# A change to a kernel

A Trainium2 kernel in Tile for eight cores. Each change is traced through the code before it is run; then its result is given, and at the end why.

## The inputs

From the reference program:

~~~python
kernel_name = 'mk_prb_d2_jaxref_r8_cee307'
~~~

The reference program's inputs, by name, type and shape, before any split over the cores:

~~~text
L0_attn_x: bfloat16 [8, 512, 128]
L0_attn_W_DKV: bfloat16 [128, 32]
L0_attn_W_UK: bfloat16 [32, 128]
L0_attn_W_UV: bfloat16 [32, 128]
L0_attn_W_UQ: bfloat16 [128, 128]
L0_attn_W_O: bfloat16 [128, 128]
L0_ffn_w_gate: bfloat16 [352, 128]
L0_ffn_w_up: bfloat16 [352, 128]
L0_ffn_w_down: bfloat16 [128, 352]
L1_attn_qkv_w: bfloat16 [384, 128]
L1_attn_qkv_b: bfloat16 [384]
L1_attn_out_w: bfloat16 [128, 128]
L1_attn_out_b: bfloat16 [128]
L1_attn_decay_alpha: bfloat16 [16]
L1_ffn_Wg: bfloat16 [128, 32]
L1_ffn_W1: bfloat16 [32, 128, 128]
L1_ffn_b1: bfloat16 [32, 128]
L1_ffn_W2: bfloat16 [32, 128, 128]
L1_ffn_b2: bfloat16 [32, 128]
~~~

## The kernel

This version passes the check below.

~~~python
import numpy as np
import ml_dtypes
import concourse.bass as bass
from concourse import mybir
F = mybir.ActivationFunctionType
A = mybir.AluOpType
X = mybir.AxisListType.X
E = mybir.EngineType
BF = mybir.dt.bfloat16
F16 = mybir.dt.float16
F32 = mybir.dt.float32
U16 = mybir.dt.uint16
U32 = mybir.dt.uint32
I32 = mybir.dt.int32
BOUND0 = 64.0
BOUND1 = 30.0
def input_shard_spec():
    ax8 = ("core_a", "core_b", "hbm")
    return {"L0_attn_x": (ax8, None, None), "L0_ffn_w_gate": (ax8, None), "L0_ffn_w_up": (ax8, None), "L0_ffn_w_down": (ax8, None)}
def kernel(tc, ins, outs):
    nc = tc.nc
    V, S, G, T = nc.vector, nc.scalar, nc.gpsimd, nc.tensor
    ISQ = float(1.0 / np.sqrt(8.0))
    p = np.arange(128)
    bf = ml_dtypes.bfloat16
    c_id = nc.inline_tensor(np.eye(128).astype(np.float16), name="c_id")
    cb_np = np.zeros((128, 400), np.float32)
    cb_np[:, 0:128] = np.eye(128)
    cb_np[:, 128:256] = np.where(p[:, None] > p[None, :], -30000.0, 0.0)
    cb_np[:, 256:272] = p[:, None] // 8 == np.arange(16)[None, :]
    cb_np[:, 272:400] = 1.0
    c_cb = nc.inline_tensor(cb_np.astype(bf), name="c_cb")
    misc = np.zeros((128, 96), np.float32)
    for j in range(4):
        misc[:, j] = p // 8 % 4 == j
    misc[:, 4] = -p
    misc[:, 5] = -(128 - p)
    for d in (1, 2, 3):
        misc[:, 5 + d] = -(128 * d - p)
        misc[:, 8 + d] = -(p + 128 * (d - 1))
    misc[:, 12:16] = -0.5
    misc[:, 16:48] = np.arange(32)[None, :]
    misc[:, 48:64] = 1.0
    misc[:, 64:80] = p[:, None] // 8 == np.arange(16)[None, :]
    c_misc = nc.inline_tensor(misc, name="c_misc")
    c_dist = nc.inline_tensor(np.abs(p[:, None] - p[None, :]).astype(np.float32), name="c_dist")
    qi = p[:, None, None] + 128 * np.arange(4)[None, :, None]
    ki = np.arange(512)[None, None, :]
    c_mask4 = nc.inline_tensor(np.where(ki > qi, -1e30, 0.0).astype(np.float32), name="c_mask4")
    c_dist4 = nc.inline_tensor(np.abs(ki - qi).astype(np.float32), name="c_dist4")
    with (
        tc.sbuf_pool(name="cst", bufs=1) as cst,
        tc.sbuf_pool(name="wk", bufs=2) as wk,
        tc.sbuf_pool(name="wk1", bufs=1) as wk1,
        tc.sbuf_pool(name="pp", bufs=4) as pp,
        tc.sbuf_pool(name="pP", bufs=6) as pP,
        tc.psum_pool(name="psS", bufs=2) as psS,
        tc.psum_pool(name="psC", bufs=1) as psC,
        tc.psum_pool(name="psM", bufs=3) as psM,
        tc.tile_pool(name="dr", bufs=1, space=bass.MemoryType.DRAM) as dr,
    ):
        def ct(shape, dt, name):
            return cst.tile(shape, dt, name=name)
        def mm(shape, dt=F32):
            return psM.tile(shape, dt, name="mm", tag="mm")
        def load(dst, src, eng=None):
            (eng or nc.sync).dma_start(out=dst, in_=src)
        def sload(dst, src):
            nc.scalar.dma_start(out=dst, in_=src)
        nhalf = ct([128, 4], F32, "nhalf")
        x = ct([128, 4, 128], BF, "x")
        abc = ct([128, 16], BF, "abc")
        ident = ct([128, 128], F16, "ident")
        wgu = ct([88, 128], BF, "wgu")
        wdn = ct([16, 352], BF, "wdn")
        wdkv = ct([128, 32], BF, "wdkv")
        wuq = ct([128, 128], BF, "wuq")
        wukv = ct([32, 2, 128], BF, "wukv")
        ms = ct([128, 96], F32, "ms")
        cb = ct([128, 400], BF, "cb")
        dist = ct([128, 128], F32, "dist")
        wo = ct([128, 128], BF, "wo")
        qkvw = ct([128, 3, 128], BF, "qkvw")
        qkb = ct([128, 2], BF, "qkb")
        vb = ct([128, 128], BF, "vb")
        outw = ct([128, 128], BF, "outw")
        outb = ct([128, 128], BF, "outb")
        wg = ct([128, 32], BF, "wg")
        b2 = ct([32, 128], BF, "b2")
        w1 = ct([128, 32, 128], BF, "w1")
        w2 = ct([128, 32, 128], BF, "w2")
        dum = ct([1, 1], F32, "dum")
        hg = ct([128, 4, 32, 128], BF, "hg")
        w1h = w1[:].bitcast(F16)
        load(x[:], ins["L0_attn_x"][0].rearrange("(n p) d -> p n d", p=128))
        sload(abc[:], ins["L1_attn_decay_alpha"][None, :].to_broadcast([128, 16]))
        load(cb[:], c_cb[:, :])
        sload(dist[:], c_dist[:, :])
        load(wdkv[:], ins["L0_attn_W_DKV"][:, :])
        load(wukv[:, 0], ins["L0_attn_W_UK"][:, :])
        load(wukv[:, 1], ins["L0_attn_W_UV"][:, :])
        load(ident[:], c_id[:, :])
        load(wgu[0:44], ins["L0_ffn_w_gate"][:, :])
        load(wgu[44:88], ins["L0_ffn_w_up"][:, :])
        load(wdn[:], ins["L0_ffn_w_down"][:, :])
        load(wuq[:], ins["L0_attn_W_UQ"][:, :])
        load(ms[:], c_misc[:, :])
        load(wo[:], ins["L0_attn_W_O"][:, :])
        load(qkvw[:], ins["L1_attn_qkv_w"].rearrange("(t o) i -> o t i", o=128))
        load(outb[:], ins["L1_attn_out_b"][None, :].to_broadcast([128, 128]))
        load(qkb[:], ins["L1_attn_qkv_b"][0:256].rearrange("(t o) -> o t", o=128))
        load(vb[:], ins["L1_attn_qkv_b"][256:384][None, :].to_broadcast([128, 128]))
        load(outw[:], ins["L1_attn_out_w"][:, :])
        load(wg[:], ins["L1_ffn_Wg"][:, :])
        load(b2[:], ins["L1_ffn_b2"][:, :])
        for i in range(4):
            load(w1[0:127, 8 * i:8 * i + 8], ins["L1_ffn_W1"][8 * i:8 * i + 8, 0:127].rearrange("e d h -> d e h"))
        load(w1[127:128], ins["L1_ffn_b1"][:, :].rearrange("(o e) h -> o e h", o=1))
        V.memset(hg[:, 0], 0.0)
        for i in range(2):
            load(hg[0:127, 0, 16 * i:16 * i + 16], ins["L1_ffn_W1"][16 * i:16 * i + 16, 127:128].rearrange("e o h -> o e h").to_broadcast([127, 16, 128]))
        for i in range(4):
            load(w2[:, 8 * i:8 * i + 8], ins["L1_ffn_W2"][8 * i:8 * i + 8].rearrange("e h d -> h e d"))
        identb, neg, hsel, one_b = cb[:, 0:128], cb[:, 128:256], cb[:, 256:272], cb[0:16, 272:400]
        def layernorm_stats(src, n, name):
            st = wk.tile([128, n, 6], F32, name=name + "st")
            mv = wk.tile([128, n, 2], F32, name=name + "mv")
            for i in range(n):
                V.bn_stats(out=st[:, i], in_=src(i))
            for i in range(n):
                V.bn_aggr(out=mv[:, i], in_=st[:, i])
            rs = wk.tile([128, n], F32, name=name + "rs")
            G.tensor_scalar(out=rs[:], in0=mv[:, :, 1], scalar1=1e-5, scalar2=1.0, op0=A.add, op1=A.mult)
            G.tensor_tensor(out=rs[:], in0=rs[:], in1=nhalf[:, 0:n], op=A.pow)
            return mv, rs
        def guard(qf_, kT_, bound, tag, nm, fill=lambda: None):
            mx2 = wk.tile([16, 2], F32, name="gm" + tag)
            sqs = []
            for t, src in ((0, qf_), (1, kT_)):
                sq = wk.tile([128, 512], BF, name="sq")
                V.tensor_tensor(out=sq[:], in0=src[:], in1=src[:], op=A.mult)
                ph_ = mm([16, 512])
                T.matmul(ph_[:], hsel, sq[:], start=True, stop=True)
                sqs.append(ph_)
            fill()
            for t in range(2):
                V.tensor_reduce(out=mx2[:, t:t + 1], in_=sqs[t][:], axis=X, op=A.max)
            fl = wk.tile([16, 1], BF, name="gf" + tag)
            V.tensor_scalar(out=fl[:], in0=mx2[:, 0:1], scalar1=mx2[:, 1:2], scalar2=bound * abs(bound), op0=A.mult, op1=A.is_gt)
            pf = mm([128, 1])
            T.matmul(pf[:], one_b, fl[:], start=True, stop=True)
            ok = ct([128, 1], F32, "ok" + tag)
            V.tensor_scalar(out=ok[:], in0=pf[:], scalar1=0.5, scalar2=None, op0=A.is_lt)
            mcols = ms[:, 0:4] if nm == 4 else ms[:, 64:80]
            mko = ct([128, nm], F32, "mko" + tag)
            V.tensor_scalar(out=mko[:], in0=mcols, scalar1=ok[:, 0:1], scalar2=None, op0=A.mult)
            bad = ct([1, 1], I32, "bad" + tag)
            V.tensor_scalar(out=bad[:], in0=ok[0:1], scalar1=0.5, scalar2=None, op0=A.is_lt)
            return ok, bad, mko
        def ctx_T(cxr, src, ok=None):
            ctn = wk.tile([128, 16, 8], F16, name="ctn")
            if ok is None:
                V.tensor_tensor(out=ctn[:], in0=src, in1=cxr.unsqueeze(2).to_broadcast([128, 16, 8]), op=A.mult)
            else:
                V.scalar_tensor_tensor(out=ctn[:], in0=src, scalar=ok, in1=cxr.unsqueeze(2).to_broadcast([128, 16, 8]),
                                       op0=A.mult, op1=A.mult)
            pt = mm([128, 128], F16)
            T.transpose(pt[:], ctn[:].rearrange("p h d -> p (h d)"), ident[:])
            cT_ = pp.tile([128, 128], F16, name="ctxT")
            V.tensor_copy(cT_[:], pt[:])
            return cT_
        def safe_attention(bad, q_, k_, v_of, bias4, coef, wo_, res):
            rv = nc.values_load(bad[:], min_val=0, max_val=1, skip_runtime_bounds_check_because="0/1 flag")
            with tc.If(rv > 0):
                with tc.For_i(0, 4, 1) as qb:
                    qs = bass.ds(qb * 128, 128)
                    bt = wk1.tile([128, 512], F32, name="sbias")
                    load(bt[:], bias4[:, bass.ds(qb, 1)].rearrange("p o k -> p (o k)"))
                    cx = psC.tile([128, 16, 9], F32, name="cx", tag="cx")
                    for h in range(16):
                        r = slice(32 * (h // 4), 32 * (h // 4) + 32)
                        q1 = wk1.tile([128, 128], F16, name="sq1")
                        V.tensor_scalar(out=q1[r], in0=q_[r, qs], scalar1=ms[r, h % 4:h % 4 + 1], scalar2=None, op0=A.mult)
                        ps = psS.tile([128, 512], F32, name="s", tag="s")
                        T.matmul(ps[:], q1[r], k_[r], start=True, stop=True)
                        sc = wk1.tile([128, 512], F32, name="ssc")
                        V.scalar_tensor_tensor(out=sc[:], in0=bt[:], scalar=coef(h), in1=ps[:], op0=A.mult, op1=A.add)
                        m_ = wk1.tile([128, 1], F32, name="sm")
                        V.tensor_reduce(out=m_[:], in_=sc[:], axis=X, op=A.max)
                        V.tensor_scalar(out=m_[:], in0=m_[:], scalar1=-1.0, scalar2=None, op0=A.mult)
                        P = wk1.tile([128, 512], F16, name="sP")
                        S.activation(P[:], sc[:], F.Exp, bias=m_[:, 0:1])
                        pt = mm([128, 4, 128], F16)
                        for kb in range(4):
                            T.transpose(pt[:, kb], P[:, 128 * kb:128 * kb + 128], ident[:])
                        PT = wk1.tile([128, 4, 128], F16, name="sPT")
                        V.tensor_copy(PT[:], pt[:])
                        for kb in range(4):
                            T.matmul(cx[:, h], PT[:, kb], v_of(kb, h), start=h == 0 and kb == 0, stop=h == 15 and kb == 3, skip_group_check=True)
                    rc = wk1.tile([128, 16], F32, name="rc")
                    V.reciprocal(out=rc[:], in_=cx[:, :, 8])
                    cT_ = ctx_T(rc[:], cx[:, :, 0:8])
                    acc = mm([128, 128])
                    T.matmul(acc[:], cT_[:], wo_, start=True, stop=True)
                    rv_ = res[:, bass.ds(qb, 1)].rearrange("p o d -> p (o d)")
                    V.tensor_tensor(out=rv_, in0=acc[:], in1=rv_, op=A.add)
        def qstats(nat, P, n, nb, tag, pre=1.0, tie=False, wp=None):
            wp = wp or wk1
            am = wp.tile([P, n, nb], F32, name="am" + tag)
            V.tensor_reduce(out=am[:], in_=nat, axis=X, op=A.max, apply_absolute_value=True)
            sc = wp.tile([P, n, nb], F32, name="sc" + tag)
            V.tensor_scalar(out=sc[:], in0=am[:], scalar1=pre / 6.0, scalar2=1e-12, op0=A.mult, op1=A.max)
            r = wp.tile([P, n, nb], F32, name="r" + tag)
            V.tensor_scalar(out=r[:], in0=sc[:], scalar1=(1.0 + 2.0 ** -22 if tie else 1.0) / pre, scalar2=None, op0=A.mult)
            sh = wp.tile([P, n, nb], F16, name="sh" + tag)
            V.tensor_copy(sh[:], sc[:])
            V.reciprocal(out=r[:], in_=r[:])
            return r, sh
        def qscale(src, st, P, n, nb, tag, f32=True, tt=None, wp=None):
            wp = wp or wk1
            xs = wp.tile([P, n, 16, nb], F32 if f32 else F16, name="xs" + tag)
            (tt or V).tensor_tensor(out=xs[:], in0=src, in1=st[0][:].unsqueeze(2).to_broadcast([P, n, 16, nb]), op=A.mult)
            return xs
        def qexp(xs, P, n, nb, tag, f32=True, wp=None):
            wp = wp or wk1
            D_, I_, M_, C_ = (F32, I32, 0x7F800000, 1.5 * 2.0 ** 22) if f32 else (F16, U16, 0x7C00, 768.0)
            e = wp.tile([P, n, 16, nb], D_, name="e" + tag)
            V.tensor_scalar(out=e[:].bitcast(I_), in0=xs[:].bitcast(I_), scalar1=M_, scalar2=None, op0=A.bitwise_and)
            V.tensor_scalar(out=e[:], in0=e[:], scalar1=1.0, scalar2=C_, op0=A.max, op1=A.mult)
            return e
        def qround(xs, e, st, P, n, nb, out, tt=None):
            tt = tt or V
            tt.tensor_tensor(out=xs[:], in0=xs[:], in1=e[:], op=A.add)
            tt.tensor_tensor(out=xs[:], in0=xs[:], in1=e[:], op=A.subtract)
            tt.tensor_tensor(out=out, in0=xs[:], in1=st[1][:].unsqueeze(2).to_broadcast([P, n, 16, nb]), op=A.mult)
        CH = ((0, 128), (128, 128), (256, 96))
        x1 = ct([128, 4, 128], F32, "x1")
        x1b = ct([128, 4, 128], F32, "x1b")
        xr = ct([128, 4, 128], F32, "xr")
        va = ct([128, 4, 16, 9], F16, "va")
        va1 = ct([128, 4, 16, 9], F32, "va1")
        qm = ct([128, 16, 512], F16, "qm")
        kT = ct([128, 512], F16, "kT")
        qf = ct([128, 512], F16, "qf")
        minew = ct([128, 136], F16, "minew")
        everyw = ct([128, 8, 136], F16, "everyw")
        xqT = ct([128, 512], F16, "xqT")
        dtab = ct([128, 16, 128], BF, "dtab")
        tab = ct([128, 8, 16], F32, "tab")
        al = ct([128, 16], F32, "al")
        nal = ct([128, 16], F32, "nal")
        targ = ct([128, 8, 16], F32, "targ")
        ax = ct([128, 16], F32, "ax")
        def attn0(qb, cx=None, part=slice(None)):
            first = cx is None
            if first:
                cx = psC.tile([128, 16, 9], F32, name="cx", tag="cx")
            units = [(kb, gp) for kb in range(qb, -1, -1) for gp in range(2)]
            for kb, gp in units[part]:
                ps = psS.tile([128, 2, 4, 128], F32, name="s", tag="s")
                for gi in range(2):
                    g = 2 * gp + gi
                    r = slice(32 * g, 32 * g + 32)
                    T.matmul(ps[:, gi], kT[r, 128 * kb:128 * kb + 128], qm[r, 0:4, 128 * qb:128 * qb + 128], start=True, stop=True)
                P = pP.tile([128, 2, 4, 128], BF, name="P", tag="P")
                S.activation(P[:], ps[:], F.Exp)
                if kb == qb:
                    G.affine_select(out=P[:], in_=P[:], pattern=[[0, 2], [0, 4], [1, 128]], compare_op=A.is_ge, fill=0.0, base=0, channel_multiplier=-1)
                for gi in range(2):
                    for j in range(4):
                        h = 4 * (2 * gp + gi) + j
                        T.matmul(cx[:, h], P[:, gi, j], va[:, kb, h], start=first, stop=(kb, gp, gi, j) == (0, 1, 1, 3), skip_group_check=True)
                        first = False
            return cx
        hh2 = {}
        def ffn_gate(i):
            if i % 2 == 0:
                hh2[0] = wk.tile([128, 2, 16, 22], F32, name="hh")
            pg = mm([128, 22, 16])
            T.matmul(pg[:].rearrange("p b j -> p (b j)"), xqT[:, 128 * i:128 * i + 128], everyw[:, :, 0:44], start=True, stop=True)
            pu = mm([128, 22, 16])
            T.matmul(pu[:].rearrange("p b j -> p (b j)"), xqT[:, 128 * i:128 * i + 128], everyw[:, :, 44:88], start=True, stop=True)
            th = wk.tile([128, 22, 16], F32, name="th")
            S.activation(th[:], pg[:], F.Tanh, scale=0.5)
            return hh2[0], th, pg, pu
        def ffn_h(i, g_):
            hh, th, pg, pu = g_
            h1 = wk.tile([128, 22, 16], F32, name="h1")
            V.scalar_tensor_tensor(out=h1[:], in0=th[:], scalar=1.0, in1=pg[:], op0=A.add, op1=A.mult)
            V.tensor_tensor(out=hh[:, i % 2].rearrange("p j b -> p b j"), in0=h1[:], in1=pu[:], op=A.mult)
        def ffn_quant(hh):
            hq = wk.tile([128, 2, 16, 22], F16, name="hq")
            st = qstats(hh[:].rearrange("p n j b -> p n b j"), 128, 2, 22, "h", pre=0.5, wp=wk)
            xs = qscale(hh[:], st, 128, 2, 22, "h", f32=False, wp=wk)
            qround(xs, qexp(xs, 128, 2, 22, "h", f32=False, wp=wk), st, 128, 2, 22, hq[:])
            return hq
        def ffn_hT(hq):
            res = []
            for k_ in range(2):
                hf = hq[:, k_].rearrange("p j b -> p (j b)")
                pt = mm([128, 3, 128], F16)
                for c, (o, w) in enumerate(CH):
                    T.transpose(pt[0:w, c], hf[:, o:o + w], ident[:])
                hT = pp.tile([128, 3, 128], F16, name="hT", tag="hT")
                V.tensor_copy(hT[:, 0:2], pt[:, 0:2])
                V.tensor_copy(hT[0:96, 2], pt[0:96, 2])
                res.append(hT)
            return res
        def out0(i, cx, _):
            rc = wk.tile([128, 16], F32, name="rc")
            V.reciprocal(out=rc[:], in_=cx[:, :, 8])
            cT_ = ctx_T(rc[:], cx[:, :, 0:8], ok0[:, 0:1])
            return cT_
        def x1_of(i, cT_, hT):
            acc = mm([128, 128])
            for c, (o, w) in enumerate(CH):
                T.matmul(acc[:], hT[0:w, c], everyw[0:w, :, 88 + 16 * c:104 + 16 * c], start=c == 0, stop=False)
            T.matmul(acc[:], cT_[:], wo[:], start=False, stop=True)
            V.tensor_tensor(out=x1[:, i], in0=acc[:], in1=xr[:, i], op=A.add)
            G.tensor_tensor(out=x1b[:, i], in0=x1[:, i], in1=outb[:], op=A.add)
        xn2T = ct([128, 512], F16, "xn2T")
        def ln2_stats(i0):
            return layernorm_stats(lambda i: x1[:, i0 + i], 2, "l1")
        xnm = ct([128, 512], F16, "xnm")
        xnr = ct([128, 4, 128], F16, "xnr")
        def ln2_apply(i0, mr):
            xs_ = []
            for k_ in range(2):
                i = i0 + k_
                V.tensor_scalar(out=xnr[:, i, 0:127], in0=x1[:, i, 0:127], scalar1=mr[0][:, k_, 0:1], scalar2=mr[1][:, k_:k_ + 1], op0=A.subtract, op1=A.mult)
                xn2 = wk.tile([128, 128], F16, name="xn2")
                V.tensor_scalar(out=xn2[:], in0=x1[:, i], scalar1=mr[0][:, k_, 0:1], scalar2=mr[1][:, k_:k_ + 1], op0=A.subtract, op1=A.mult)
                xs_.append(xn2)
            pt = mm([128, 2, 2, 128], F16)
            for k_ in range(2):
                T.transpose(pt[:, 0, k_], xnr[:, i0 + k_], ident[:])
            for k_ in range(2):
                T.transpose(pt[:, 1, k_], xs_[k_][:], ident[:])
            V.tensor_copy(xnm[:, 128 * i0:128 * i0 + 256], pt[:, 0].rearrange("p a b -> p (a b)"))
            V.tensor_copy(xn2T[:, 128 * i0:128 * i0 + 256], pt[:, 1].rearrange("p a b -> p (a b)"))
        def moe1(i):
            for e8 in range(4):
                ph = psS.tile([128, 2, 4, 128], F32, name="s", tag="s")
                for gi in range(2):
                    e0 = 8 * e8 + 4 * gi
                    for k_ in range(4):
                        T.matmul(ph[:, gi, k_], w1h[:, e0 + k_], xnm[:, 128 * i:128 * i + 128], start=k_ == 0, stop=k_ == 3, skip_group_check=True)
                S.activation(hg[:, i, 8 * e8:8 * e8 + 8].rearrange("p (a b) t -> p a b t", a=2), ph[:], F.Gelu)
        wqkvT = ct([128, 3, 128], BF, "wqkvT")
        outwT = ct([128, 128], BF, "outwT")
        with tc.manual_schedule(engines={E.Activation, E.DVE, E.Pool}):
            G.memset(nhalf[:], -0.5)
            G.memset(va[:], 1.0)
            G.memset(va1[:], 1.0)
            V.memset(dum[:], 0.0)
            V.memset(minew[:, 88:136], 0.0)
            G.memset(xnr[:, :, 127:128], 1.0)
            S.activation(dum[:], dum[:], F.Exp)
            S.activation(ax[:], abc[:], F.Abs)
            S.activation(ax[:], ax[:], F.Exp, scale=-1.0)
            S.activation(ax[:], ax[:], F.Ln, bias=1.0)
            mv, rs = layernorm_stats(lambda i: x[:, i], 4, "l0")
            pw = mm([32, 128], BF)
            T.transpose(pw[:], wdkv[:], identb)
            wdT_ = wk1.tile([32, 128], BF, name="wdT_")
            V.tensor_copy(wdT_[:], pw[:])
            pw2 = mm([128, 256])
            T.matmul(pw2[:], wdT_[:], wukv[:].rearrange("p a b -> p (a b)"), start=True, stop=True)
            wkv = wk1.tile([128, 256], F16, name="wkv")
            V.tensor_copy(wkv[:], pw2[:])
            V.scalar_tensor_tensor(out=al[:], in0=abc[:], scalar=0.0, in1=ax[:], op0=A.max, op1=A.add)
            V.tensor_scalar(out=nal[:], in0=al[:], scalar1=-1.0, scalar2=None, op0=A.mult)
            xn = wk1.tile([128, 4, 128], F16, name="xn")
            xnT = wk1.tile([128, 512], F16, name="xnT")
            pt = mm([128, 512], F16)
            for i in range(4):
                V.tensor_scalar(out=xn[:, i], in0=x[:, i], scalar1=mv[:, i, 0:1], scalar2=rs[:, i:i + 1], op0=A.subtract, op1=A.mult)
                T.transpose(pt[:, 128 * i:128 * i + 128], xn[:, i], ident[:])
            for h in range(8):
                S.activation(dtab[:, h], dist[:], F.Exp, scale=nal[:, h:h + 1])
            wgn = wgu[:].rearrange("p (n b j) -> p n b j", n=1, j=16)
            stg = qstats(wgn, 88, 1, 8, "wg", tie=True)
            V.tensor_copy(xnT[:], pt[:])
            xsg = qscale(wgn.rearrange("p n b j -> p n j b"), stg, 88, 1, 8, "wg", tt=G)
            pk = mm([128, 512])
            T.matmul(pk[:], wkv[:, 0:128], xnT[:], start=True, stop=True)
            S.copy(kT[:], pk[:])
            pq = mm([128, 512])
            T.matmul(pq[:], wuq[:], xnT[:], start=True, stop=True)
            wdnn = wdn[:].rearrange("p (n b j) -> p n b j", n=1, j=16)
            std = qstats(wdnn, 16, 1, 22, "wd", tie=True)
            xsd = qscale(wdnn.rearrange("p n b j -> p n j b"), std, 16, 1, 22, "wd", tt=G)
            V.tensor_scalar(out=qf[:], in0=pq[:], scalar1=ISQ, scalar2=None, op0=A.mult)
            pv = mm([128, 4, 128])
            for i in range(4):
                T.matmul(pv[:, i], xnT[:, 128 * i:128 * i + 128], wkv[:, 128:256], start=True, stop=True)
            S.copy(va[:, :, :, 0:8], pv[:].rearrange("p n (h d) -> p n h d", d=8))
            wexp = {}
            def wfill():
                wexp["g"] = qexp(xsg, 88, 1, 8, "wg")
                wexp["d"] = qexp(xsd, 16, 1, 22, "wd")
            ok0, bad0, mko0 = guard(qf, kT, BOUND0, "0", 4, wfill)
            wgq = wk1.tile([88, 1, 16, 8], F16, name="wgq")
            qround(xsg, wexp["g"], stg, 88, 1, 8, wgq[:], tt=G)
            wdq = wk1.tile([16, 1, 16, 22], F16, name="wdq")
            qround(xsd, wexp["d"], std, 16, 1, 22, wdq[:], tt=G)
            for h in range(8, 16):
                S.activation(dtab[:, h], dist[:], F.Exp, scale=nal[:, h:h + 1])
            for j in range(4):
                V.tensor_scalar(out=qm[:, j], in0=qf[:], scalar1=mko0[:, j:j + 1], scalar2=None, op0=A.mult)
            G.tensor_copy(xr[:], x[:])
            safe_attention(bad0, qf, kT, lambda kb, h: va[:, kb, h], c_mask4, lambda h: ms[:, 48:49], wo[:], xr)
            cx0 = attn0(0)
            xnf = wk1.tile([128, 4, 16, 8], F32, name="xnf")
            for i in range(4):
                V.tensor_scalar(out=xnf[:, i].rearrange("p j b -> p b j"), in0=x[:, i].rearrange("p (b j) -> p b j", j=16),
                                scalar1=mv[:, i, 0:1], scalar2=rs[:, i:i + 1], op0=A.subtract, op1=A.mult)
            xq = wk1.tile([128, 4, 16, 8], F16, name="xq")
            stx = qstats(xnf[:].rearrange("p n j b -> p n b j"), 128, 4, 8, "x")
            xsx = qscale(xnf[:], stx, 128, 4, 8, "x")
            cx1 = attn0(1)
            pw = mm([128, 88], F16)
            T.transpose(pw[:], wgq[:, 0].rearrange("p j b -> p (j b)"), ident[0:88, 0:88])
            pw1 = mm([128, 48], F16)
            for c, (o, w) in enumerate(CH):
                T.transpose(pw1[0:w, 16 * c:16 * c + 16], wdq[:, 0].rearrange("p j b -> p (j b)")[:, o:o + w], ident[0:16, 0:16])
            V.tensor_copy(minew[:, 0:88], pw[:])
            V.tensor_copy(minew[:, 88:120], pw1[:, 0:32])
            V.tensor_copy(minew[0:96, 120:136], pw1[0:96, 32:48])
            with tc.collective(replica_groups=[list(range(8))], shared_outs=[everyw[:]], sems=1) as cc:
                (recv,) = cc.sems
                cc.remote_dma_broadcast_einops(everyw[:], minew[:], remote_sem=recv, repeat="R p f -> S p R f")
                cc.wait_inc(recv, 16, acquire=[everyw[:]])
            qround(xsx, qexp(xsx, 128, 4, 8, "x"), stx, 128, 4, 8, xq[:])
            pt2 = mm([128, 512], F16)
            for i in range(4):
                T.transpose(pt2[:, 128 * i:128 * i + 128], xq[:, i].rearrange("p j b -> p (j b)"), ident[:])
            c0 = out0(0, cx0, None)
            V.tensor_copy(xqT[:], pt2[:])
            def w1fix(c):
                G.tensor_tensor(out=w1h[:, 4 * c:4 * c + 4], in0=w1[:, 4 * c:4 * c + 4], in1=hg[:, 0, 4 * c:4 * c + 4], op=A.subtract)
            w1fix(0)
            w1fix(1)
            g0 = ffn_gate(0)
            ffn_h(0, g0)
            cx2 = attn0(2, None, slice(0, 1))
            g1 = ffn_gate(1)
            ffn_h(1, g1)
            cx2 = attn0(2, cx2, slice(1, 2))
            g2 = ffn_gate(2)
            ffn_h(2, g2)
            c1 = out0(1, cx1, None)
            w1fix(2)
            w1fix(3)
            cx2 = attn0(2, cx2, slice(2, 4))
            g3 = ffn_gate(3)
            ffn_h(3, g3)
            cx2 = attn0(2, cx2, slice(4, 6))
            hq = ffn_quant(g0[0])
            c2 = out0(2, cx2, None)
            hTa, hTb = ffn_hT(hq)
            cx3 = attn0(3, None, slice(0, 4))
            hq = ffn_quant(g2[0])
            x1_of(0, c0, hTa)
            x1_of(1, c1, hTb)
            mr = ln2_stats(0)
            cx3 = attn0(3, cx3, slice(4, 8))
            for c in range(4, 8):
                w1fix(c)
            V.tensor_tensor(out=targ[:], in0=ms[:, 4:12].unsqueeze(2).to_broadcast([128, 8, 16]),
                            in1=al[:].unsqueeze(1).to_broadcast([128, 8, 16]), op=A.mult)
            S.activation(tab[:], targ[:], F.Exp)
            hTc, hTd = ffn_hT(hq)
            ln2_apply(0, mr)
            c3 = out0(3, cx3, None)
            x1_of(2, c2, hTc)
            x1_of(3, c3, hTd)
            mr = ln2_stats(2)
            pw = mm([128, 3, 128], BF)
            for t in range(3):
                T.transpose(pw[:, t], qkvw[:, t], identb)
            V.tensor_copy(wqkvT[:], pw[:])
            pw = mm([128, 128], BF)
            T.transpose(pw[:], outw[:], identb)
            V.tensor_copy(outwT[:], pw[:])
            ln2_apply(2, mr)
            moe1(0)
            moe1(1)
            pq = mm([128, 512])
            T.matmul(pq[:], wqkvT[:, 0], xn2T[:], start=True, stop=True)
            qf1 = ct([128, 512], F16, "qf1")
            qkbf = ct([128, 2], F32, "qkbf")
            V.tensor_copy(qkbf[:], qkb[:])
            V.tensor_scalar(out=qf1[:], in0=pq[:], scalar1=qkbf[:, 0:1], scalar2=ISQ, op0=A.add, op1=A.mult)
            pk = mm([128, 512])
            T.matmul(pk[:], wqkvT[:, 1], xn2T[:], start=True, stop=True)
            kT1 = ct([128, 512], F16, "kT1")
            V.tensor_scalar(out=kT1[:], in0=pk[:], scalar1=qkbf[:, 1:2], scalar2=None, op0=A.add)
            ok1, bad1, mko1 = guard(qf1, kT1, BOUND1, "1", 16)
            for h in range(16):
                (G if h in (6, 7, 14, 15) else V).tensor_scalar(out=qm[:, h], in0=qf1[:], scalar1=mko1[:, h:h + 1], scalar2=1.0, op0=A.mult, op1=A.mult)
            pv = mm([128, 4, 128])
            for i in range(4):
                T.matmul(pv[:, i], xn2T[:, 128 * i:128 * i + 128], wqkvT[:, 2], start=True, stop=True)
            V.tensor_tensor(out=va1[:, :, :, 0:8], in0=pv[:].rearrange("p n (h d) -> p n h d", d=8),
                            in1=vb[:].rearrange("p (h d) -> p h d", d=8).unsqueeze(1).to_broadcast([128, 4, 16, 8]), op=A.add)
            vd = ct([128, 4, 4, 16, 9], BF, "vd")
            for qb in range(4):
                for kb in range(4):
                    if qb == kb:
                        G.tensor_copy(vd[:, kb, qb], va1[:, kb])
                    else:
                        ti = 2 + (qb - kb) - 1 if qb > kb else 5 + (kb - qb) - 1
                        G.tensor_tensor(out=vd[:, kb, qb], in0=va1[:, kb], in1=tab[:, ti].unsqueeze(2).to_broadcast([128, 16, 9]), op=A.mult)
            moe1(2)
            pl = mm([128, 4, 32])
            for i in range(4):
                T.matmul(pl[:, i], xn2T[:, 128 * i:128 * i + 128], wg[:], start=True, stop=True)
            lg = ct([128, 4, 32], F32, "lg")
            V.tensor_copy(lg[:], pl[:])
            mx = ct([128, 4, 8], F32, "mx")
            ix = ct([128, 4, 8], U32, "ix")
            for i in range(4):
                V.max(out=mx[:, i], in_=lg[:, i])
                V.max_index(out=ix[:, i], in_max=mx[:, i], in_values=lg[:, i])
            ixf = ct([128, 4, 2], F32, "ixf")
            V.tensor_copy(ixf[:], ix[:, :, 0:2])
            ld = ct([128, 4, 33], F32, "ld")
            V.tensor_tensor(out=ld[:, :, 0:32], in0=lg[:], in1=mx[:, :, 0:1].to_broadcast([128, 4, 32]), op=A.subtract)
            V.tensor_tensor(out=ld[:, :, 32:33], in0=mx[:, :, 1:2], in1=mx[:, :, 0:1], op=A.subtract)
            S.activation(ld[:], ld[:], F.Tanh, scale=0.5)
            den = ct([128, 4, 33], F32, "den")
            V.tensor_scalar(out=den[:], in0=ld[:], scalar1=-1.0, scalar2=1.0, op0=A.mult, op1=A.add)
            V.reciprocal(out=den[:], in_=den[:])
            V.scalar_tensor_tensor(out=ld[:], in0=ld[:], scalar=1.0, in1=den[:], op0=A.add, op1=A.mult)
            zz = ct([128, 4], F32, "zz")
            V.tensor_reduce(out=zz[:], in_=ld[:, :, 0:32], axis=X, op=A.add)
            V.reciprocal(out=zz[:], in_=zz[:])
            pd = ct([128, 4], F32, "pd")
            V.tensor_scalar(out=pd[:], in0=ld[:, :, 32], scalar1=-0.5, scalar2=0.5, op0=A.mult, op1=A.add)
            V.tensor_tensor(out=pd[:], in0=pd[:], in1=zz[:], op=A.mult)
            S.activation(pd[:], pd[:], F.Tanh)
            wt = ct([128, 2, 4], F32, "wt")
            V.tensor_scalar(out=wt[:, 0], in0=pd[:], scalar1=0.5, scalar2=0.5, op0=A.mult, op1=A.add)
            V.tensor_scalar(out=wt[:, 1], in0=pd[:], scalar1=-0.5, scalar2=0.5, op0=A.mult, op1=A.add)
            cw = ct([128, 4, 32], F32, "cw")
            cw2 = ct([128, 4, 32], F32, "cw2")
            cwh = ct([128, 4, 32], F16, "cwh")
            io = ms[:, 16:48].unsqueeze(1).to_broadcast([128, 4, 32])
            for k_, dst in ((0, cw), (1, cw2)):
                V.tensor_tensor(out=dst[:], in0=io, in1=ixf[:, :, k_:k_ + 1].to_broadcast([128, 4, 32]), op=A.is_equal)
                V.tensor_tensor(out=dst[:], in0=dst[:], in1=wt[:, k_].unsqueeze(2).to_broadcast([128, 4, 32]), op=A.mult)
            V.tensor_tensor(out=cwh[:], in0=cw[:], in1=cw2[:], op=A.add)
            pcw = mm([32, 512], F16)
            for i in range(4):
                T.transpose(pcw[:, 128 * i:128 * i + 128], cwh[:, i], ident[:])
            cwT = ct([32, 512], BF, "cwT")
            V.tensor_copy(cwT[:], pcw[:])
            dcw = dr.tile([4, 32, 128], BF, name="dcw")
            load(dcw[:, :, :].rearrange("i e t -> e i t"), cwT[:].rearrange("e (i t) -> e i t", i=4))
            crep = []
            for i in range(4):
                cr = wk.tile([128, 32, 128], BF, name="crep")
                for hf_ in range(2):
                    load(cr[:, 16 * hf_:16 * hf_ + 16], dcw[i, 16 * hf_:16 * hf_ + 16, :].unsqueeze(0).to_broadcast([128, 16, 128]))
                crep.append(cr)
            moe1(3)
            safe_attention(bad1, qf1, kT1, lambda kb, h: vd[:, kb, kb, h], c_dist4, lambda h: nal[:, h:h + 1], outwT[:], x1b)
            accm = mm([128, 4, 128])
            for i in range(4):
                T.matmul(accm[:, i], cwT[:, 128 * i:128 * i + 128], b2[:], start=i == 0, stop=False, skip_group_check=True)
            def hs(i):
                for e8 in range(4):
                    V.tensor_tensor(out=hg[:, i, 8 * e8:8 * e8 + 8], in0=hg[:, i, 8 * e8:8 * e8 + 8], in1=crep[i][:, 8 * e8:8 * e8 + 8], op=A.mult)
            def w2mm(i):
                for e in range(32):
                    T.matmul(accm[:, i], hg[:, i, e], w2[:, e], start=False, stop=e == 31 and i == 3, skip_group_check=True)
            def attn1(qb):
                cx = psC.tile([128, 3, 16, 9], F32, name="cx", tag="cx")
                order = [qb] + [kb for kb in range(4) if kb != qb]
                first = True
                for n_, kb in enumerate(order):
                    for gp in range(2):
                        ps = psS.tile([128, 2, 4, 128], F32, name="s", tag="s")
                        for gi in range(2):
                            g = 2 * gp + gi
                            T.matmul(ps[:, gi], kT1[:, 128 * kb:128 * kb + 128], qm[:, 4 * g:4 * g + 4, 128 * qb:128 * qb + 128], start=True, stop=True)
                        P = pP.tile([128, 2, 4, 128], BF, name="P", tag="P")
                        S.activation(P[:], ps[:], F.Exp)
                        if kb == qb:
                            V.tensor_tensor(out=P[:], in0=P[:], in1=dtab[:, 8 * gp:8 * gp + 8].rearrange("p (a b) q -> p a b q", a=2), op=A.mult)
                        side = 0 if kb < qb else (1 if kb > qb else 2)
                        for gi in range(2):
                            for j in range(4):
                                h = 4 * (2 * gp + gi) + j
                                T.matmul(cx[:, side, h], P[:, gi, j], vd[:, kb, qb, h], start=first,
                                         stop=(n_, gp, gi, j) == (3, 1, 1, 3), skip_group_check=True)
                                first = False
                return cx
            fin = ct([128, 4, 128], BF, "fin")
            def out1(qb, cx):
                tot = wk.tile([128, 16, 9], F32, name="tot")
                t2 = wk.tile([128, 16, 9], F32, name="t2")
                if qb > 0:
                    V.tensor_tensor(out=t2[:], in0=cx[:, 0], in1=tab[:, 0].unsqueeze(2).to_broadcast([128, 16, 9]), op=A.mult)
                    V.tensor_tensor(out=tot[:], in0=cx[:, 2], in1=t2[:], op=A.add)
                if qb < 3:
                    t3 = wk.tile([128, 16, 9], F32, name="t3")
                    V.tensor_tensor(out=t3[:], in0=cx[:, 1], in1=tab[:, 1].unsqueeze(2).to_broadcast([128, 16, 9]), op=A.mult)
                    V.tensor_tensor(out=tot[:], in0=(tot[:] if qb > 0 else cx[:, 2]), in1=t3[:], op=A.add)
                rc = wk.tile([128, 16], F32, name="rc")
                V.reciprocal(out=rc[:], in_=tot[:, :, 8])
                cT_ = ctx_T(rc[:], tot[:, :, 0:8], ok1[:, 0:1])
                acc = mm([128, 128])
                T.matmul(acc[:], cT_[:], outwT[:], start=True, stop=True)
                w2mm(qb)
                V.tensor_tensor(out=x1b[:, qb], in0=accm[:, qb], in1=x1b[:, qb], op=A.add)
                V.tensor_tensor(out=fin[:, qb], in0=acc[:], in1=x1b[:, qb], op=A.add)
            every = ct([128, 4, 8, 128], BF, "every")
            def send(i):
                with tc.collective(replica_groups=[list(range(8))], shared_outs=[every[:, i]], sems=1) as cc:
                    (recv,) = cc.sems
                    cc.remote_dma_broadcast_einops(every[:, i], fin[:, i], remote_sem=recv, repeat="R p f -> S p R f")
                    cc.wait_inc(recv, 16, acquire=[every[:, i]])
                for hf_ in range(2):
                    (nc.scalar if i == 3 and hf_ else nc.sync).dma_start(out=outs[0][4 * hf_:4 * hf_ + 4, 128 * i:128 * i + 128, :].rearrange("r p d -> p r d"), in_=every[:, i, 4 * hf_:4 * hf_ + 4])
            for qb in range(4):
                hs(qb)
                cx = attn1(qb)
                out1(qb, cx)
                send(qb)
~~~

## The check

Each version is built for the chip and then run in the instruction-level simulator with its race detector on. The run must end, and the outputs must be finite and agree with the reference within bounds. A version can fail by a data race, a semaphore race, a deadlock, NaN or inf, wrong values, a read of memory that it has not written, or a refusal by the build. The simulator fills memory that was never written with NaN and refuses most reads of bytes that still belong to an earlier tile. Tile gives a tile its slot at its first write; tiles of one tag take their slots in the order in which the code first writes them, while other ready work may be reordered; a deadlock over slots is found when the kernel is built.

## Change 1, to the kernel above

~~~diff
--- before.py
+++ after.py
@@ -115,12 +115,7 @@
         load(b2[:], ins["L1_ffn_b2"][:, :])
         for i in range(4):
             load(w1[0:127, 8 * i:8 * i + 8], ins["L1_ffn_W1"][8 * i:8 * i + 8, 0:127].rearrange("e d h -> d e h"))
-        load(w1[127:128], ins["L1_ffn_b1"][:, :].rearrange("(o e) h -> o e h", o=1))
         V.memset(hg[:, 0], 0.0)
-        for i in range(2):
-            load(hg[0:127, 0, 16 * i:16 * i + 16], ins["L1_ffn_W1"][16 * i:16 * i + 16, 127:128].rearrange("e o h -> o e h").to_broadcast([127, 16, 128]))
-        for i in range(4):
-            load(w2[:, 8 * i:8 * i + 8], ins["L1_ffn_W2"][8 * i:8 * i + 8].rearrange("e h d -> h e d"))
         identb, neg, hsel, one_b = cb[:, 0:128], cb[:, 128:256], cb[:, 256:272], cb[0:16, 272:400]
         def layernorm_stats(src, n, name):
             st = wk.tile([128, n, 6], F32, name=name + "st")
@@ -348,7 +343,7 @@
                 S.activation(hg[:, i, 8 * e8:8 * e8 + 8].rearrange("p (a b) t -> p a b t", a=2), ph[:], F.Gelu)
         wqkvT = ct([128, 3, 128], BF, "wqkvT")
         outwT = ct([128, 128], BF, "outwT")
-        with tc.manual_schedule(engines={E.Activation, E.DVE, E.Pool}):
+        with tc.manual_schedule(engines={E.Activation, E.DVE, E.Pool, E.SP}):
             G.memset(nhalf[:], -0.5)
             G.memset(va[:], 1.0)
             G.memset(va1[:], 1.0)
@@ -431,6 +426,13 @@
                 (recv,) = cc.sems
                 cc.remote_dma_broadcast_einops(everyw[:], minew[:], remote_sem=recv, repeat="R p f -> S p R f")
                 cc.wait_inc(recv, 16, acquire=[everyw[:]])
+            gate_ = wk1.tile([1, 8], F16, name="gate_")
+            load(gate_[:], everyw[0:1, :, 0])
+            load(w1[127:128], ins["L1_ffn_b1"][:, :].rearrange("(o e) h -> o e h", o=1))
+            for i in range(2):
+                load(hg[0:127, 0, 16 * i:16 * i + 16], ins["L1_ffn_W1"][16 * i:16 * i + 16, 127:128].rearrange("e o h -> o e h").to_broadcast([127, 16, 128]))
+            for i in range(4):
+                load(w2[:, 8 * i:8 * i + 8], ins["L1_ffn_W2"][8 * i:8 * i + 8].rearrange("e h d -> h e d"))
             qround(xsx, qexp(xsx, 128, 4, 8, "x"), stx, 128, 4, 8, xq[:])
             pt2 = mm([128, 512], F16)
             for i in range(4):
@@ -559,11 +561,13 @@
             dcw = dr.tile([4, 32, 128], BF, name="dcw")
             load(dcw[:, :, :].rearrange("i e t -> e i t"), cwT[:].rearrange("e (i t) -> e i t", i=4))
             crep = []
-            for i in range(4):
+            def load_crep(i):
                 cr = wk.tile([128, 32, 128], BF, name="crep")
                 for hf_ in range(2):
                     load(cr[:, 16 * hf_:16 * hf_ + 16], dcw[i, 16 * hf_:16 * hf_ + 16, :].unsqueeze(0).to_broadcast([128, 16, 128]))
                 crep.append(cr)
+            load_crep(0)
+            load_crep(1)
             moe1(3)
             safe_attention(bad1, qf1, kT1, lambda kb, h: vd[:, kb, kb, h], c_dist4, lambda h: nal[:, h:h + 1], outwT[:], x1b)
             accm = mm([128, 4, 128])
@@ -626,6 +630,8 @@
                     (nc.scalar if i == 3 and hf_ else nc.sync).dma_start(out=outs[0][4 * hf_:4 * hf_ + 4, 128 * i:128 * i + 128, :].rearrange("r p d -> p r d"), in_=every[:, i, 4 * hf_:4 * hf_ + 4])
             for qb in range(4):
                 hs(qb)
+                if qb < 2:
+                    load_crep(qb + 2)
                 cx = attn1(qb)
                 out1(qb, cx)
                 send(qb)
~~~

### Trace

1. The hunks, in order.
 - The w1 row 127 load, the two hg row-block loads and the four w2 loads leave the preamble. `V.memset(hg[:, 0], 0.0)` stays there.
 - `E.SP` joins the `manual_schedule` engine set, so the DMAs on the sync queue keep code order in that block.
 - After the first collective come a new wk1 tile `gate_` [1, 8] F16, a load into it from `everyw[0:1, :, 0]`, and the seven moved loads.
 - The four-trip crep loop becomes `load_crep(i)`, called for 0 and 1 before `moe1(3)`. Tag crep in wk has bufs=2.
 - In the last loop `load_crep(qb + 2)` runs for qb 0 and 1, after `hs(qb)`.

2. Moved w1 row. Does anything read `w1[127:128]` before its new place? The readers are `w1fix(c)`, with `in0=w1[:, 4 * c:4 * c + 4]`, and `moe1` through `w1h`. The first call, `w1fix(0)`, stands after `V.tensor_copy(xqT[:], pt2[:])`, below the new loads, and the last calls (c = 4..7) are lower still. Rows 0 to 126 are still loaded in the preamble. The subtraction therefore sees 128 written rows, with a read-after-write dependency on the load. Closed by the position of `w1fix(0)`.

3. Moved hg loads. The memset zeroes all 128 partitions of `hg[:, 0]`, then two loads overwrite rows 0..126 for e in 0..15 and 16..31. Could the memset now land after the load? It stays earlier in code, and Tile tracks the write-after-write on hg. Row 127 keeps zero, so b1 in w1 row 127 passes through the subtraction unchanged. Can `moe1(0)` overwrite `hg[:, 0]` before a w1fix has read it? `w1fix(4..7)` stand before `ln2_apply(0, mr)`, and `moe1(0)` follows `ln2_apply(2, mr)`; the Gelu write into `hg[:, 0]` has a write-after-read on those Pool reads. The values are those of the old order.

4. Moved w2 loads. The only reader is `w2mm`, `T.matmul(accm[:, i], hg[:, i, e], w2[:, e], ...)`, called from `out1` near the end. For e = 0, 15 and 31 the bytes come from i = 0, 1 and 3, all four of which are kept. Every byte has its writer before the read.

5. The gate load. Source `everyw[0:1, :, 0]` has shape [1, 8] with element step 136; the destination is [1, 8]. Both are F16, so there is no cast, and the sync queue may carry it. The strided last dim costs one descriptor per element, 8 in all, far below 65,535. The partition comes from dim 0 on both sides. Is everyw written? `cc.wait_inc(recv, 16, acquire=[everyw[:]])` precedes it and acquires the whole tile; column 0 of each of the eight blocks comes from minew, filled by `V.tensor_copy(minew[:, 0:88], pw[:])`. A cross-core overwrite under the read is excluded, as the only broadcast into everyw is this one. Nothing reads `gate_`, so its value reaches no output. Its tag has one tile, so no slot wait arises. It adds 16 bytes of payload per partition, too little to need a space sum.

6. Does the SP stall at the gate close a cycle? The SP queue in the block runs: the bias load inside the first If, the gate load, the w1, hg and w2 loads, the dcw load, crep 0 and 1, the bias load in the second If, then the tail. The gate load waits for eight cores' broadcasts. Each broadcast needs minew, which needs wgq and wdq, from wgu, wdn and ident; all of those load in the preamble. The guard and first `safe_attention` need only earlier loads too. No input of the broadcast lies behind the gate on SP. Pool then waits in `w1fix(0)` for w1 and hg, whose moved loads need only the gate to have issued and, for hg, the preamble's memset. Every edge runs forward in code.

7. Program order on SP versus completion. Does correctness rest on the gate ordering the later DMAs? The Trainium skill's DMA page says that placing two DMAs on one queue does not order them; here w1, hg and w2 share no bytes with `gate_`, so only timing depends on it. The dcw write and crep reads do share bytes; dcw is a Tile DRAM tile, so the reads wait on its semaphore.

8. Crep slots, by hand. `load_crep(0)` takes slot 0 and `load_crep(1)` slot 1.
 - qb = 0: `hs(0)` reads crep[0] in four multiplies; `load_crep(2)` then waits for those reads and takes slot 0.
 - qb = 1: `hs(1)` reads crep[1]; `load_crep(3)` takes slot 1.
 - qb = 2: `hs(2)` reads crep[2], appended in trip 0. qb = 3: `hs(3)` reads crep[3]. The guard `if qb < 2` yields indices 2 and 3 only.
 Had loads 2 and 3 stayed ahead of the second If on an ordered SP queue, the If's bias load would sit behind a wait for `hs(0)`, which follows that If. The new placement avoids exactly that cycle.

9. Tail order on SP: crep 2, stores of `send(0)`, crep 3, stores of `send(1)`, and so on. Crep 2 waits on DVE's `hs(0)`, issued before `attn1(0)`. The `send(0)` stores wait on the collective, which needs `fin[:, 0]` on each core; `out1(0)` needs hg block 0, w2, crep[0] and crep[1] at most, none queued behind those stores. Crep 3 follows them and needs `hs(1)`, which DVE reaches after `out1(0)`. `hs(3)` needs crep 3, issued before the `send(1)` stores. Between cores each waits only on the same or an earlier send. No wait points backward.

10. The two Ifs with SP ordered. The second If's bias load follows crep 0 and 1 on SP; those need cwT, written on DVE before `moe1(3)`. The If needs `bad1`, also earlier on DVE. Which queue carries the collective's own instructions is not printed; wherever they sit, their code order precedes the gate and the stores.

11. Weighing. No reader lost its writer, no new operand breaks a shape or queue rule, and every slot wait is met by earlier code. The riskiest new access is `load_crep(2)` reusing slot 0, closed by `hs(qb)` standing above it; next is the gate load, closed by the acquire on everyw. The residue is the builder's handling of SP in the ordered set. Forecast: this version is expected to pass.

Verdict before the run: it passes the check (chance of passing: 85 in 100).

### Result

The version passed the check.

## Why change 1 passed

A near version deadlocked:

~~~text
concourse.bass_interp.DeadlockException: Deadlock detected!
Tile crep_1513 (needed by I-1514, InstDMACopy from kernel.py::67) is waiting for a slot of tag 'crep' (without tag= or offset=, a tile's tag is its name) of pool 'wk' (bufs=2); all of that tag's slots are held by crep_1507, crep_1510.
If the tiles on a line above must be live at the same time, raise bufs= for their tag or give some of them another tag.
Core 0, ins I-1515, InstDMACopy from kernel.py::67 deadlocked waiting for instruction I-1514, InstDMACopy from kernel.py::67 to start in instruction I-1515
[cut]
~~~

From that version to this one:

~~~diff
--- before.py
+++ after.py
@@ -562,9 +562,11 @@
             load(dcw[:, :, :].rearrange("i e t -> e i t"), cwT[:].rearrange("e (i t) -> e i t", i=4))
             crep = []
-            for i in range(4):
+            def load_crep(i):
                 cr = wk.tile([128, 32, 128], BF, name="crep")
                 for hf_ in range(2):
                     load(cr[:, 16 * hf_:16 * hf_ + 16], dcw[i, 16 * hf_:16 * hf_ + 16, :].unsqueeze(0).to_broadcast([128, 16, 128]))
                 crep.append(cr)
+            load_crep(0)
+            load_crep(1)
             moe1(3)
             safe_attention(bad1, qf1, kT1, lambda kb, h: vd[:, kb, kb, h], c_dist4, lambda h: nal[:, h:h + 1], outwT[:], x1b)
@@ -629,4 +631,6 @@
             for qb in range(4):
                 hs(qb)
+                if qb < 2:
+                    load_crep(qb + 2)
                 cx = attn1(qb)
                 out1(qb, cx)
~~~

With `E.SP` in `manual_schedule`, the sync queue keeps code order, so a crep load that waits for a slot holds every later sync load. The place most easily broken is the second `safe_attention`. Its arm contains `load(bt[:], bias4[:, bass.ds(qb, 1)]...)` on that queue, and the tail's `hs` multiplies, the only readers of crep, stand after the If in code.

Tag crep in `wk` has two slots. In the near version `for i in range(4)` put all four loads before `moe1(3)` and the If. The third tile needed a slot whose readers `hs(0)` come after the If, while the If's load sat behind that third load on SP. Its message agrees: `crep_1513` waits for a slot held by `crep_1507` and `crep_1510`, and I-1515, from the same `load` line and likely the second half-load of that tile, waits for I-1514 to start. The message printed is cut, so the closing link through the If is likely rather than shown.

Here only `load_crep(0)` and `load_crep(1)` precede the If, filling both slots without a wait. `if qb < 2: load_crep(qb + 2)` stands after `hs(qb)`, so each reuse waits only for reads already issued: crep 2 for `hs(0)`, crep 3 for `hs(1)`.

On a chip. No chip run of this version is shown, and a pass in the simulator leaves that open.

The trace in hindsight. The forecast was right. Step 8 decided it: two crep tiles before the If, the third after `hs(0)`, the fourth after `hs(1)`; it also named the cycle that the near version's message fits. Step 9 is inexact rather than wrong about crep in "`out1(0)` needs hg block 0, w2, crep[0] and crep[1] at most": in code order `hs(1)` follows `out1(0)` and `send(0)`, so crep[1] is not needed and the bound "at most" on crep holds with room; the list also leaves out operands such as `cx` and `outwT`, which wait on no load behind those stores, so the conclusion stands. Step 10 leaves the collective's queue open as not printed, and step 11 keeps a doubt about the ordered SP set; the pass shows that neither broke this build, but it does not show which queue the collective uses. The counts in steps 4, 5 and 8 hold.

To carry over. When an engine's DMA queue is put into a fixed code order, check for each load that reuses a pool slot that the readers freeing the slot stand earlier in code and do not themselves depend on a later load of that queue, an If's inner load included.
